# A change to a kernel

A Trainium2 kernel in raw Bass. Each change is traced through the code before it is run; then its result is given, and at the end why.

## The inputs

From the reference program:

~~~python
kernel_name = 'mk_gnn_preln_d1_gnn_r8_0f360e'
_drawn_inputs = setup_inputs
def setup_inputs(seed: int=0):
    np.random.seed(seed)
    _w = jnp.asarray
    def _rec_inputs():
        import jax
        import jax.numpy as jnp
        _gk = jax.random.key(seed)
        x = -0.0009044 + 1 * jax.random.normal(jax.random.fold_in(_gk, 1), (12500, 16), jnp.float32)
        src = jax.random.randint(jax.random.fold_in(_gk, 2), (400000,), 0, 12500, jnp.int32)
        dst = jnp.minimum((12500 * jax.random.uniform(jax.random.fold_in(_gk, 3), (400000,)) ** 2.0).astype(jnp.int32), 99999)
        _o = jnp.argsort(dst, stable=True)
        src = src[_o]
        dst = dst[_o]
        edge_attr_64 = -2.32664e-05 + 0.999985 * jax.random.normal(jax.random.fold_in(_gk, 12), (400000, 64), jnp.float32)
        edge_weight1 = jax.random.uniform(jax.random.fold_in(_gk, 13), (400000, 1), jnp.float32, 0.0, 1)
        return (x, src, dst, edge_attr_64, edge_weight1)
    x, src, dst, edge_attr_64, edge_weight1 = _rec_inputs()
    def _L0_gnn_setup():
        import jax, jax.numpy as jnp
        import numpy as np
        N_NODES = 12500
        N_EDGES = 800000
        H = 16
        RF_DIM = 64
        key = jax.random.key(seed)
        ks = jax.random.split(key, 7)
        feat = jax.random.normal(ks[0], (N_NODES, H), dtype=jnp.float32)
        review_feat = jax.random.normal(ks[1], (N_EDGES, RF_DIM), dtype=jnp.float32)
        edge_w = jax.random.uniform(ks[2], (N_EDGES, 1), dtype=jnp.float32)
        src_idx = jax.random.randint(ks[3], (N_EDGES,), 0, N_NODES, dtype=jnp.int32)
        dst_idx = jax.random.randint(ks[4], (N_EDGES,), 0, N_NODES, dtype=jnp.int32)
        b1 = float(np.sqrt(6.0 / (H + H)))
        W_node = jax.random.uniform(ks[5], (H, H), minval=-b1, maxval=b1, dtype=jnp.float32)
        b2 = float(np.sqrt(6.0 / (H + RF_DIM)))
        W_review = jax.random.uniform(ks[6], (H, RF_DIM), minval=-b2, maxval=b2, dtype=jnp.float32)
        return {'feat': feat, 'review_feat': review_feat, 'edge_w': edge_w, 'src_idx': src_idx, 'dst_idx': dst_idx, 'W_node': W_node, 'W_review': W_review}
    _L0_gnn_all = _L0_gnn_setup()
    _L0_gnn_in = {k: v for k, v in _L0_gnn_all.items() if k in ('W_node', 'W_review')}
    del _L0_gnn_all
    return {'x': x, 'src': src, 'dst': dst, 'edge_attr_64': edge_attr_64, 'edge_weight1': edge_weight1, 'L0_gnn_W_node': _L0_gnn_in['W_node'], 'L0_gnn_W_review': _L0_gnn_in['W_review']}
def setup_inputs(seed=0):
    import zlib
    import numpy as np
    out = dict(_drawn_inputs(seed))
    spreads = {}
    factors = {}
    for name, (base, spread) in spreads.items():
        noise = np.random.default_rng([zlib.crc32(name.encode()), seed]).standard_normal(out[name].shape)
        drawn = base * np.exp(spread * noise) if base else spread * noise
        out[name] = jnp.asarray(drawn.astype(out[name].dtype))
    for name, factor in factors.items():
        out[name] = (out[name] * factor).astype(out[name].dtype)
    return out
~~~

## The kernel

This version passes the check below. Parts that the changes do not touch are left out, as marked.

~~~python
from contextlib import ExitStack
import concourse.bass as bass
from concourse import mybir
ALU = mybir.AluOpType
ACT = mybir.ActivationFunctionType
AX = mybir.AxisListType
F32 = mybir.dt.float32
I32 = mybir.dt.int32
F16 = mybir.dt.float16
U8 = mybir.dt.uint8
P = 128
J = 5
GROUP = J * P
WINDOW = 64
EPS = 1e-5
BANK = 512
LISTS = 125
CHUNK = 25 * P
GATHERED = 10
SORTED = 15
GROUPS = LISTS // J
CHUNKS = 98
NA = 4
LOW = NA * P
STEPS = 16
RANKS = P // STEPS
WIDTH = (4, 6, 7, 7, 7, 8, 8, 8, 8, 8, 8, 8, 7, 7, 6, 5)
BACK = (12.0, 10.0, 12.0, 13.0, 12.0, 14.5, 15.0, 15.5, 16.25, 17.5, 17.0, 16.5, 15.0, 16.0, 14.0, 13.0)
WIDEST = 8
COPIES = [sum(w > WIDEST // 2 for w in WIDTH[:x]) for x in range(STEPS + 1)]
FOLD = WIDEST // 2
SHIFT = 2 * NA
ROUNDS_SRC = 12
def start_of(j):
    x = j // RANKS
    return int(min(max((49 * (2 * j + 1)) / 128 - BACK[x], 0) // 1, CHUNKS - NA * WIDTH[x]))
START = [start_of(j) for j in range(P)]
BLOCKS = STEPS // 2
COLS = 2 * RANKS
HOT = COLS * LISTS + 4
SCALE = 8192.0
ROUNDER = float(3 << 22)
RS = 5
RP = 8
RH = 4
SUMS = [[]] + [list(range(25 * (x - 1) // 15, 25 * x // 15)) for x in range(1, STEPS)]
REST = GATHERED * GROUPS - SORTED * STEPS
PER_PHASE = STEPS + GROUPS
def step_of(g):
    return [y for y in range(STEPS) if g in SUMS[y]][0]
def place_p(x, last):
    return min(x, REST if last else x) + sum(len(SUMS[y]) for y in range(x))
def place_s(g, last):
    x = step_of(g)
    return min(x + 1, REST if last else x + 1) + g
def bass_gnn_preln(
# ... lines 57 to 60 left out
    edge_attr: bass.AP,
    edge_weight: bass.AP,
    w_node: bass.AP,
    w_review: bass.AP,
    out: bass.AP,
):
    N, H = x.shape
    E, R = edge_attr.shape
    F = R + H
    FS = R + 2 * H
    C = LISTS
    NP = N // C
    TILES = E // P
    NG = TILES // J
    NQ = GATHERED * GROUPS
    NSG = SORTED * GROUPS
    QT = GATHERED * LISTS
    NPAD = CHUNKS * P
    assert E == C * CHUNK and TILES == (GATHERED + SORTED) * LISTS and N == C * NP
    assert N <= NPAD <= N + WINDOW and REST > 0
    h_ext = nc.dram_tensor("h_ext", (2 * NPAD, H), F32, kind="Internal").ap()
    low_dram = nc.dram_tensor("low_dram", (1, SORTED * P * LISTS + 4), F16, kind="Internal").ap()
    base_dram = nc.dram_tensor("base_dram", (2, NG), F32, kind="Internal").ap()
    BLOCK = 32
    QB = NPAD // (4 * BLOCK)
    ROUNDS = 7
    RB = QB // ROUNDS
    LAST = (N - 3 * QB * BLOCK) // BLOCK
    REST_ROWS = N - (3 * QB + LAST) * BLOCK
    assert QB == ROUNDS * RB and 0 < REST_ROWS and QB - RB < LAST < QB
    def by_blocks(dram, sbuf, low, high):
        for q in range(4):
            end = high if q < 3 else min(high, LAST)
            first = q * QB
            yield (dram[(first + low) * BLOCK:(first + end) * BLOCK, :].rearrange("(k p) f -> p k f", p=BLOCK),
                   sbuf[q * BLOCK:(q + 1) * BLOCK, low:end, :])
        if high == QB:
            yield (dram[N - REST_ROWS:N, :], sbuf[3 * BLOCK:3 * BLOCK + REST_ROWS, LAST, :])
    with ExitStack() as ctx:
        def sb(name, shape, dt=F32):
            return ctx.enter_context(nc.sbuf_tensor(name, shape, dt))
        def sem(name):
            return ctx.enter_context(nc.semaphore(name))
        acc_raw = sb("acc", [P, N + WINDOW])
        acc = acc_raw[0:FS, :]
        base_row = acc_raw[FS:FS + 1, 0:NG].bitcast(I32)
        rel_t = sb("rel_t", [P, TILES])
        wgt_t = sb("wgt_t", [P, TILES])
        idx_t = sb("idx_t", [P, QT], I32)
        pos_t = sb("pos_t", [P, SORTED, GROUPS, J + 1], F16)
        digit0 = sb("digit0", [C, SORTED, P], F16)
        digit_now = sb("digit_now", [C, SORTED, P], F16)
        table = sb("table", [P, 2, CHUNKS, H], F16)
        ident = sb("ident", [P, P])
        mask = sb("mask", [C, WIDEST, P], U8)
        low_all = sb("low_all", [P, 2, HOT], F16)
        big = sb("big", [P, 2 * NA * HOT // 2 + P * H])
        masked = sb("masked", [C, RANKS, FOLD, H])
        hot = big[:, 0:NA * HOT].bitcast(F16).rearrange("p (k a n) -> p k a n", k=2, a=NA)
        found_h = big[0:C, NA * HOT:NA * HOT + P * H].rearrange("p (j f) -> p j f", f=H)
        src_f = big[0:C, 0:CHUNK]
# ... lines 122 to 128 left out
        out_sb = big[:, at + QB * H:at + 2 * QB * H].rearrange("p (k f) -> p k f", f=H)
        turned_back = big[:, NA * HOT:NA * HOT + 2 * RB * BLOCK].rearrange("p (i k f) -> p i k f", i=2, f=BLOCK)
        assert at + 2 * QB * H <= NA * HOT
        key_a = src_f[:, GATHERED * P:].rearrange("p (u j) -> p u j", j=P)
        by_rank_raw = sb("by_rank", [P, LISTS * H])
        by_rank = by_rank_raw[:].bitcast(F16).rearrange("p (i f l) -> p i f l", i=2, f=H)
        key_b = by_rank_raw[0:C, 0:SORTED * P].rearrange("p (u j) -> p u j", j=P)
        node = wgt_f[:, 0:SORTED * P].rearrange("p (u j) -> p u j", j=P)
        temp = dst_f[:, 0:SORTED * P].rearrange("p (u j) -> p u j", j=P)
        low_sb = by_rank_raw[:, 0:SORTED * LISTS // 2 + 1].bitcast(F16)[:, 0:SORTED * LISTS].rearrange("p (u l) -> p u l", l=LISTS)
        mid = sb("mid", [P, RS * J * (FS + WINDOW + WINDOW // 2)])
        vals_s = mid[:, 0:RS * J * FS].rearrange("p (s j f) -> p s j f", s=RS, f=FS)
        sel_s = mid[:, RS * J * FS:RS * J * (FS + WINDOW)].rearrange("p (s j w) -> p s j w", s=RS, w=WINDOW)
        hit_s = mid[:, RS * J * (FS + WINDOW):].bitcast(F16).rearrange("p (s j w) -> p s j w", s=RS, w=WINDOW)
        x_sb = mid[0:C, 0:NP * H].rearrange("p (i f) -> p i f", f=H)
        xc = mid[0:C, NP * H:2 * NP * H].rearrange("p (i f) -> p i f", f=H)
        sq = mid[0:C, 2 * NP * H:3 * NP * H].rearrange("p (i f) -> p i f", f=H)
        vals_p = sb("vals_p", [P, RP, J, F])
        sel_p = sb("sel_p", [P, RH, J, WINDOW])
        hit_p = sb("hit_p", [P, RH, J, WINDOW], F16)
        perm_raw = sb("perm", [P, RS * P * (J + 1) // 2])
        perm = perm_raw[:].bitcast(F16).rearrange("p (s e q) -> p s e q", s=RS, q=J + 1)
        h_rows = perm_raw[:, 0:CHUNKS * H]
        iota_i = sel_p[:, 0, 0:2, :].rearrange("p j w -> p (j w)").bitcast(I32)
        back_row = sel_p[:, 0, 2:4, :].rearrange("p j w -> p (j w)")
        start_row = sel_p[:, 3, 0:2, :].rearrange("p j w -> p (j w)")
        stat = sel_p[0:C, 1:3].rearrange("p s j w -> p (s j w)")[:, 0:4 * NP].rearrange("p (k i) -> p k i", k=4)
        iota = sb("iota", [P, P])
        edge_no = sb("edge_no", [P, P, J + 1], F16)
        own_i = sb("own_i", [P, NA], I32)
        own = sb("own", [P, NA])
        digit = sb("digit", [P, WIDEST], F16)
        width_row = sb("width_row", [P, P])
        top_row = sb("top_row", [P, P])
        zeros = sb("zeros", [P, H])
        ones = sb("ones", [P, P])
        w_rows = sb("w_rows", [H, FS])
        w_cols = sb("w_cols", [FS, BLOCK])
        span = sb("span", [C, 3, J])
        span_row = low_all[0:1].rearrange("p k n -> p (k n)").bitcast(F32)[:, 0:2 * NG].rearrange("p (k g) -> p k g", k=2)
        reach = sb("reach", [1, 4])
        reach_i = sb("reach_i", [1, 1], I32)
        over = sb("over", [P, 2])
        turn = sb("turn", [P, 8])
        turn_i = sb("turn_i", [1, 1], I32)
        count_p = sb("count_p", [P, 1])
        count_s = sb("count_s", [P, 1])
        h_only = sb("h_only", [P, 1])
        found = [ctx.enter_context(nc.psum_tensor(f"found{i}", [P, 2 * BANK], F32)) for i in range(2)]
        seg = [ctx.enter_context(nc.psum_tensor(f"seg{i}", [P, BANK], F32)) for i in range(2)]
        edge_h = [ctx.enter_context(nc.psum_tensor(f"edge_h{i}", [P, BANK], F32)) for i in range(2)]
        HP = J * 2 * H
        turn_bank = [found[0][:, 0:BANK], found[0][:, BANK:2 * BANK], found[1][:, 0:BANK], found[1][:, BANK:2 * BANK]]
# ... lines 182 to 186 left out
        w_in = sem("w_in")
# ... lines 188 to 205 left out
        turned = sem("turned")
        placed = sem("placed")
        low_stored = sem("low_stored")
        w_scaled = sem("w_scaled")
        w_placed = sem("w_placed")
        pass_open = sem("pass_open")
        begun_sp, begun_pool, begun_act, begun_dve, begun_pe = [sem(f"begun_{e}") for e in ("sp", "pool", "act", "dve", "pe")]
        next_step = sem("next_step")
        NEXT = 20
# ... lines 215 to 220 left out
        masked_low = sem("masked_low")
        masked_in = sem("masked_in")
        folded = sem("folded")
        chosen = sem("chosen")
        ranks_turned = sem("ranks_turned")
        rank_top = sem("rank_top")
        rank_in = sem("rank_in")
        perm_in = sem("perm_in")
        unsorted = sem("unsorted")
        h_placed = sem("h_placed")
        ea_s = [sem(f"ea_s{s}") for s in range(RS)]
        ea_p = [sem(f"ea_p{s}") for s in range(RP)]
        h_in = [sem(f"h_in{s}") for s in range(RP)]
        hit_s_in = sem("hit_s_in")
        hit_p_in = sem("hit_p_in")
        sel_s_in = sem("sel_s_in")
        sel_p_in = sem("sel_p_in")
        summed_s = sem("summed_s")
        summed_p = sem("summed_p")
        acc_step = sem("acc_step")
        over_found = sem("over_found")
        over_all = sem("over_all")
# ... lines 243 to 249 left out
        PARTS = 4
# ... lines 251 to 253 left out
        FIRST_REL = len(idx_parts)
        FIRST_WGT = FIRST_REL + len(tile_parts)
        FIRST_W = FIRST_WGT + len(tile_parts)
        FIRST_POS = FIRST_W + 1
        FIRST_LOW = FIRST_POS + len(rank_parts)
        TURNS = FIRST_LOW + len(rank_parts)
        HALF_F = H // 2
        def groups_ahead(x):
            return SUMS[x + 2] if x + 2 < STEPS else SUMS[x + 2 - STEPS]
        def groups_unsorted(x):
            return SUMS[x + 1] if x + 1 < STEPS else []
        def seg_p(x):
            return seg[x % 2][0:F, 0:WINDOW]
        def seg_s(g):
            x = step_of(g)
            n = 1 + g - SUMS[x][0]
            return seg[x % 2][0:FS, n * WINDOW:(n + 1) * WINDOW]
        def edge_of(g):
            x = step_of(g)
            n = g - SUMS[x][0]
            return edge_h[(x + 1) % 2][:, n * HP:(n + 1) * HP]
        def passes_on(eng):
            eng.wait_ge(reach_done, 1)
            return eng.value_load(reach_i[0:1, 0:1], min_val=1, max_val=ROUNDS_SRC * (N // WINDOW + 1))
        @block.sync
        def _(sp):
            sp.dma_start(x_sb, x.rearrange("(p i) f -> p i f", p=C)).then_inc(x_in, 16)
            sp.dma_start(src_i.rearrange("p (u e) -> p u e", e=P), src.rearrange("(u p e) -> p u e", p=C, e=P)).then_inc(src_in, 16)
            sp.dma_start(dst_i, dst.rearrange("(c e) -> c e", c=C)).then_inc(dst_in, 16)
            sp.dma_start(wgt_f, edge_weight.rearrange("(c e) o -> c (e o)", c=C)).then_inc(wgt_in, 16)
            sp.dma_start(w_rows[:, 0:R], w_review).then_inc(w_in, 16)
            sp.dma_start(w_rows[:, R:F], w_node).then_inc(w_in, 16)
            sp.dma_start(w_rows[:, F:FS], w_node).then_inc(w_in, 16)
            sp.wait_ge(zeros_made, 1)
            for i in range(2):
                sp.dma_start(h_ext[i * NPAD + N:(i + 1) * NPAD, :], zeros[0:NPAD - N, :]).then_inc(h_second, 16)
            sp.dma_start(low_dram[:, SORTED * P * LISTS:], zeros[0:1, 0:2].bitcast(F16)).then_inc(low_stored, 16)
            sp.wait_ge(h_done, 1)
            sp.dma_start(h_ext[0:N, :].rearrange("(p i) f -> p i f", p=C), xc).then_inc(h_stored, 16)
            sp.dma_start(h_ext[NPAD:NPAD + N, :].rearrange("(p i) f -> p i f", p=C), xc).then_inc(h_second, 16)
            sp.wait_ge(span_done, 1)
            sp.dma_start(base_dram.rearrange("k (c s) -> c k s", c=C), span[:, 0:2, :]).then_inc(span_out, 16)
# ... lines 296 to 300 left out
            def load_low(u, b, slot):
                nc.sync.dma_start(low_all[:, slot, :], low_dram[:, bass.ds(u * (P * LISTS) + b * (COLS * LISTS), HOT)].to_broadcast([P, HOT])
                             ).then_inc(low_in[slot], 16)
            def load_s(u, g):
                rows = edge_attr[bass.ds((u + GATHERED) * (LISTS * P) + g * GROUP, GROUP), :]
                sp.dma_start(vals_s[:, g % RS, :, 0:R], rows.rearrange("(j e) f -> e j f", j=J)).then_inc(ea_s[g % RS], 16)
            def load_p(q, slot):
                rows = edge_attr[bass.ds(q * GROUP, GROUP), :]
                sp.dma_start(vals_p[:, slot, :, 0:R], rows.rearrange("(j e) f -> e j f", j=J)).then_inc(ea_p[slot], 16)
            end = sp.alloc_register("end_sp")
            sp.reg_mov(end, 1 << 20)
            with sp.Fori(0, end) as ps:
# ... lines 313 to 321 left out
                def low_ahead(u, x, next_u):
                    b = x // 2
                    sp.wait_ge(hot_in, ps * (SORTED * BLOCKS) + u * BLOCKS + b + 2)
                    sp.sem_inc(begun_sp, 1)
                    if b + 3 < BLOCKS:
                        load_low(u, b + 3, (b + 1) % 2)
                    else:
                        load_low(next_u, b + 3 - BLOCKS, (b + 1) % 2)
                def sums_p(q, x):
                    sp.wait_ge(summed_p, ps * NQ + q + 1)
                    sp.sem_inc(begun_sp, 1)
                    load_p(q + RP, x % RP)
                def sums_s(u, g):
                    sp.wait_ge(summed_s, ps * NSG + u * GROUPS + g + 1)
                    sp.sem_inc(begun_sp, 1)
                    if g + RS < GROUPS:
                        load_s(u, g + RS)
                    else:
                        load_s(u + 1, g + RS - GROUPS)
# ... lines 341 to 378 left out
        def _(pool):
            nc.gpsimd.memset(ident[:], 0.0).then_inc(ident_zero, 1)
            nc.gpsimd.memset(h_only[:], 1.0).then_inc(ident_zero, 1)
            pool.wait_ge(ident_zero, 2)
# ... lines 383 to 398 left out
            nc.gpsimd.memset(pos_t[:], 0.0).then_inc(made, 1)
            nc.gpsimd.memset(acc, 0.0).then_inc(acc_step, 1)
            pool.wait_ge(h_stored, 16)
            pool.wait_ge(placed, FIRST_REL)
            end = pool.alloc_register("end_pool")
            pool.reg_mov(end, 1 << 20)
# ... lines 405 to 420 left out
        def _(act):
            act.wait_ge(src_in, 16)
            nc.scalar.copy(src_f, src_i).then_inc(src_float, 1)
            act.wait_ge(var_done, 1)
            nc.scalar.activation(stat[:, 2, :], stat[:, 1, :], ACT.Sqrt, scale=1.0 / (SCALE * SCALE)).then_inc(std_done, 1)
            def place(n, dest, blocks):
                act.wait_ge(turned, n + 1)
                nc.scalar.copy(dest, turn_bank[n % 4][:, 0:blocks * C].rearrange("p (k c) -> p k c", c=C)).then_inc(placed, 1)
            act.wait_ge(made, 1)
            by_list = idx_t[:].rearrange("p (k c) -> p k c", c=C)
            for i, (k, m) in enumerate(idx_parts):
                place(i, by_list[:, k:k + m, :], m)
            rel_by_chunk = rel_t[:].rearrange("p (c k) -> p k c", c=C)
            for i, (k, m) in enumerate(tile_parts):
                place(FIRST_REL + i, rel_by_chunk[:, k:k + m, :], m)
            wgt_by_chunk = wgt_t[:].rearrange("p (c k) -> p k c", c=C)
            for i, (k, m) in enumerate(tile_parts):
                place(FIRST_WGT + i, wgt_by_chunk[:, k:k + m, :], m)
            act.wait_ge(turned, FIRST_W + 1)
            nc.scalar.copy(w_cols[:, 0:H], turn_bank[FIRST_W % 4][0:FS, 0:H]).then_inc(placed, 1)
            for i, (k, m) in enumerate(rank_parts):
                n = FIRST_POS + i
                act.wait_ge(turned, n + 1)
                nc.scalar.copy(pos_t[:, k:k + m, :, 0:J],
                               turn_bank[n % 4][:, 0:m * C].rearrange("p (k g q) -> p k g q", g=GROUPS, q=J)).then_inc(placed, 1)
            for i, (k, m) in enumerate(rank_parts):
                place(FIRST_LOW + i, low_sb[:, k:k + m, :], m)
            act.wait_ge(placed, TURNS)
            nc.scalar.dma_start(low_dram[0:1, 0:SORTED * P * LISTS].rearrange("o (u j l) -> (o j) u l", u=SORTED, l=LISTS), low_sb
                                ).then_inc(low_stored, 16)
# ... lines 451 to 461 left out
            with act.Fori(0, end) as ps:
                def weigh(sel, hit, tile):
                    for j in range(J):
                        last = nc.scalar.activation(sel[:, j, :], hit[:, j, :], ACT.Copy, scale=wgt_t[:, bass.ds(tile + j, 1)])
                    return last
                def sel_of_p(q, x):
                    act.wait_ge(hit_p_in, ps * NQ + q + 1)
                    weigh(sel_p[:, x % RH], hit_p[:, x % RH], q * J).then_inc(sel_p_in, 1)
                def sel_of_s(u, g):
                    act.wait_ge(hit_s_in, ps * NSG + u * GROUPS + g + 1)
                    weigh(sel_s[:, g % RS], hit_s[:, g % RS], u * LISTS + (QT + g * J)).then_inc(sel_s_in, 1)
                def place_h(u, g):
                    act.wait_ge(unsorted, ps * NSG + u * GROUPS + SUMS[step_of(g)][-1] + 1)
                    nc.scalar.copy(vals_s[:, g % RS, :, R:FS],
                                   edge_of(g).rearrange("p (q f) -> p q f", f=2 * H)).then_inc(h_placed, 1)
                def round_ranks(u):
                    for i in range(2):
                        act.wait_ge(ranks_turned, ps * (2 * SORTED) + u * 2 + i + 1)
                        nc.scalar.copy(by_rank[:, 0, i * HALF_F:(i + 1) * HALF_F, :],
                                       found[i][:].rearrange("p (f l) -> p f l", l=P)[:, :, 0:C]).then_inc(rank_top, 1)
                act.wait_ge(pass_open, ps + 1)
                act.wait_ge(h_back, ps * 16 + 16)
                nc.scalar.copy(table[:, 0].rearrange("p k f -> p (k f)"), h_rows).then_inc(top_done, 1)
                sel_of_p(0, 0)
                sel_of_p(1, 1)
# ... lines 487 to 512 left out
        def _(dve):
            steps = [0]
            def link(ins):
                steps[0] += 1
                ins.then_inc(chain, 1)
                dve.wait_ge(chain, steps[0])
# ... lines 519 to 524 left out
            link(nc.vector.tensor_reduce(stat[:, 0, :], sq, AX.X, ALU.add))
            nc.vector.tensor_scalar(stat[:, 1, :], stat[:, 0, :], 1.0 / H, EPS, ALU.mult, ALU.add).then_inc(var_done, 1)
            dve.wait_ge(std_done, 1)
            link(nc.vector.reciprocal(stat[:, 3, :], stat[:, 2, :]))
            nc.vector.scalar_tensor_tensor(out=xc, in0=xc, scalar=0.0,
                                           in1=stat[:, 3, :].unsqueeze(2).to_broadcast([C, NP, H]),
                                           op0=ALU.max, op1=ALU.mult).then_inc(h_done, 1)
            dve.wait_ge(dst_in, 16)
            link(nc.vector.tensor_scalar(dst_f, dst_i, float(N), None, ALU.min))
            by_group = dst_f.rearrange("c (s e) -> c s e", s=J)
            link(nc.vector.tensor_reduce(span[:, 0, :], by_group, AX.X, ALU.min))
            link(nc.vector.tensor_reduce(span[:, 2, :], by_group, AX.X, ALU.max))
            nc.vector.tensor_tensor(span[:, 1, :], span[:, 2, :], span[:, 0, :], ALU.subtract).then_inc(span_done, 1)
            nc.vector.tensor_tensor(by_group, by_group, span[:, 0, :].unsqueeze(2).to_broadcast([C, J, GROUP]),
                                    ALU.subtract).then_inc(rel_done, 1)
            dve.wait_ge(w_in, 48)
            nc.vector.tensor_scalar(w_rows[:, R:FS], w_rows[:, R:FS], 1.0 / SCALE, None, ALU.mult).then_inc(w_scaled, 1)
            dve.wait_ge(made, 1)
            dve.wait_ge(src_float, 1)
            link(nc.vector.tensor_copy(iota[:], iota_i))
            link(nc.vector.scalar_tensor_tensor(out=key_a, in0=key_a, scalar=float(P),
                                                in1=iota[0:C, :].unsqueeze(1).to_broadcast([C, SORTED, P]),
                                                op0=ALU.mult, op1=ALU.add))
            here, there = key_a, key_b
            width = 2
            while width <= P:
# ... lines 551 to 578 left out
            link(nc.vector.tensor_scalar(reach[:, 1:2], reach[:, 1:2], 1.0, None, ALU.add))
            dve.wait_ge(turned, FIRST_W)
            link(nc.vector.tensor_scalar(node, key_a, 1.0 / P, 0.5 / P - 0.5, ALU.mult, ALU.add))
            link(nc.vector.tensor_scalar(node, node, ROUNDER, None, ALU.add))
            link(nc.vector.tensor_scalar(node, node, ROUNDER, None, ALU.subtract))
            nc.vector.scalar_tensor_tensor(out=key_b, in0=node, scalar=float(-P), in1=key_a, op0=ALU.mult, op1=ALU.add).then_inc(pos_done, 1)
            dve.wait_ge(pos_done, 1)
            link(nc.vector.tensor_tensor(node, node, start_row[0:C, :].unsqueeze(1).to_broadcast([C, SORTED, P]), ALU.subtract))
# ... lines 587 to 590 left out
            link(nc.vector.tensor_scalar(temp, temp, ROUNDER, None, ALU.subtract))
            nc.vector.scalar_tensor_tensor(out=key_a, in0=temp, scalar=float(-LOW), in1=node, op0=ALU.mult, op1=ALU.add).then_inc(low_done, 1)
            nc.vector.tensor_copy(digit0[:], temp)
            link(nc.vector.tensor_copy(digit_now[:], temp))
            nc.vector.tensor_copy(own[:], own_i[:])
            nc.vector.tensor_copy(digit[:], iota[:, 0:WIDEST])
            link(nc.vector.tensor_copy(edge_no[:], iota[:].unsqueeze(2).to_broadcast([P, P, J + 1])))
            dve.wait_ge(placed, TURNS)
            def hot_column(k, a):
                return nc.vector.tensor_scalar(hot[:, k, a, :], low_all[:, k, :], own[:, a:a + 1], None, ALU.is_equal)
# ... lines 601 to 606 left out
            with dve.Fori(0, end) as ps:
                def make_hot(u, x):
                    b = x // 2 + 1
                    if x % 2 == 0:
                        ahead = ps * (SORTED * BLOCKS // 2 * 16) + u * (BLOCKS // 2 * 16) + (b // 2 * 16 + 16)
                        dve.wait_ge(low_in[b % 2], ahead)
                        hot_column(b % 2, 0)
                        hot_column(b % 2, 1)
                    else:
                        hot_column(b % 2, 2)
                        hot_column(b % 2, 3).then_inc(hot_in, 1)
                def mark(u):
                    nc.vector.tensor_tensor(mask[:], digit_now[:, bass.ds(u, 1), :].rearrange("p o j -> p (o j)").unsqueeze(1).to_broadcast([C, WIDEST, P]),
                                            digit[0:C, :].unsqueeze(2).to_broadcast([C, WIDEST, P]), ALU.is_equal).then_inc(mask_in, 1)
                def masks_of(x, low, high):
                    return mask[:, low:high, x * RANKS:(x + 1) * RANKS].rearrange("p b j -> p j b").unsqueeze(3).to_broadcast([C, RANKS, high - low, H])
                def rows_of(x, low, high):
                    return found[x % 2][0:C, :].rearrange("p (j b f) -> p j b f", j=RANKS, f=H)[:, :, low:high, :]
                def mask_low(u, x):
                    before = ps * (SORTED * STEPS) + u * STEPS + x
                    dve.wait_ge(found_in, before + 1)
                    if x == 0:
                        dve.wait_ge(mask_in, ps * SORTED + u + 1)
                    dve.wait_ge(chosen, before)
                    nc.vector.tensor_tensor(masked[:], rows_of(x, 0, FOLD), masks_of(x, 0, FOLD), ALU.mult).then_inc(masked_low, 1)
                def copy_high(u, x):
                    if WIDTH[x] == FOLD:
                        return
                    dve.wait_ge(masked_low, ps * (SORTED * STEPS) + u * STEPS + (x + 1))
                    dve.sem_inc(begun_dve, 1)
                    nc.vector.copy_predicated(masked[:, :, 0:WIDTH[x] - FOLD, :], masks_of(x, FOLD, WIDTH[x]), rows_of(x, FOLD, WIDTH[x])).then_inc(masked_in, 1)
                def fold_four(u, x):
                    if WIDTH[x] == FOLD:
                        dve.wait_ge(masked_low, ps * (SORTED * STEPS) + u * STEPS + (x + 1))
                    else:
                        dve.wait_ge(masked_in, ps * (SORTED * COPIES[STEPS]) + u * COPIES[STEPS] + COPIES[x + 1])
                    nc.vector.tensor_tensor(masked[:, :, 0:2, :], masked[:, :, 0:2, :], masked[:, :, 2:4, :], ALU.add).then_inc(folded, 1)
                def fold_two(u, x):
                    dve.wait_ge(folded, ps * (SORTED * STEPS) + u * STEPS + (x + 1))
                    nc.vector.tensor_tensor(found_h[:, x * RANKS:(x + 1) * RANKS, :], masked[:, :, 0, :], masked[:, :, 1, :], ALU.add).then_inc(chosen, 1)
                def find_hits(hit, tile):
                    return nc.vector.tensor_tensor(hit, iota[:, 0:WINDOW].unsqueeze(1).to_broadcast([P, J, WINDOW]),
                                                   rel_t[:, bass.ds(tile, J)].unsqueeze(2).to_broadcast([P, J, WINDOW]), ALU.is_equal)
                def hits_p(q, x):
                    find_hits(hit_p[:, x % RH], q * J).then_inc(hit_p_in, 1)
                def hits_s(u, g):
                    find_hits(hit_s[:, g % RS], u * LISTS + (QT + g * J)).then_inc(hit_s_in, 1)
                def make_perm(u, g):
                    nc.vector.tensor_tensor(perm[:, g % RS], edge_no[:],
                                            pos_t[:, bass.ds(u, 1), g, :].to_broadcast([P, P, J + 1]),
                                            ALU.is_equal).then_inc(perm_in, 1)
                def add_p(q, x, before):
                    base = dve.value_load(base_row[0:1, bass.ds(q, 1)], min_val=0, max_val=N)
                    dve.wait_ge(summed_p, ps * NQ + q + 1)
                    dve.wait_ge(acc_step, before)
                    window = acc[0:F, bass.ds(base, WINDOW)]
                    nc.vector.scalar_tensor_tensor(out=window, in0=seg_p(x),
                                                   scalar=count_p[0:F, 0:1], in1=window, op0=ALU.mult, op1=ALU.add).then_inc(acc_step, 1)
                def add_s(u, g, before):
                    base = dve.value_load(base_row[0:1, bass.ds(u * GROUPS + (NQ + g), 1)], min_val=0, max_val=N)
                    dve.wait_ge(summed_s, ps * NSG + u * GROUPS + SUMS[step_of(g)][-1] + 1)
                    dve.wait_ge(acc_step, before)
                    window = acc[:, bass.ds(base, WINDOW)]
                    nc.vector.scalar_tensor_tensor(out=window, in0=seg_s(g),
                                                   scalar=count_s[0:FS, 0:1], in1=window, op0=ALU.mult, op1=ALU.add).then_inc(acc_step, 1)
                def split_ranks(u):
                    for i in range(2):
                        dve.wait_ge(ranks_turned, ps * (2 * SORTED) + u * 2 + i + 1)
                        dve.wait_ge(rank_top, ps * (2 * SORTED) + u * 2 + i + 1)
                        fs = slice(i * HALF_F, (i + 1) * HALF_F)
                        nc.vector.tensor_tensor(by_rank[:, 1, fs, :],
                                                found[i][:].rearrange("p (f l) -> p f l", l=P)[:, :, 0:C],
                                                by_rank[:, 0, fs, :], ALU.subtract).then_inc(rank_in, 1)
                dve.wait_ge(top_done, ps + 1)
                nc.vector.tensor_tensor(table[:, 1].rearrange("p k f -> p (k f)"), h_rows,
                                        table[:, 0].rearrange("p k f -> p (k f)"), ALU.subtract).then_inc(table_done, 1)
                added = ps * NG + 1
                hits_p(0, 0)
                hits_p(1, 1)
# ... lines 686 to 708 left out
                with dve.Fori(0, SORTED - 1) as t:
                    added_t = dve.snap(ps * NG + t * PER_PHASE + (STEPS + 1))
                    u = t + 1
                    def add_of_p(x):
                        if SUMS[x]:
                            dve.wait_ge(summed_s, ps * NSG + t * GROUPS + SUMS[x][-1] + 1)
                            dve.sem_inc(begun_dve, 1)
                        add_p((t + 1) * STEPS + x, x, added_t + place_p(x, False))
                    def add_of_s(x, n):
                        if n < len(SUMS[x]):
                            add_s(t, SUMS[x][n], added_t + place_s(SUMS[x][n], False))
                    mark(u)
                    for step in range(STEPS):
                        if step:
                            mask_low(u, step - 1)
                            copy_high(u, step - 1)
                        make_hot(u, step)
                        if step:
                            fold_four(u, step - 1)
                        if step:
                            add_of_p(step - 1)
                            fold_two(u, step - 1)
                        for g in groups_unsorted((step + 1) % STEPS):
                            make_perm(t if step + 1 < STEPS else t + 1, g)
                        if step:
                            add_of_s(step - 1, 0)
                        hits_p((t + 1) * STEPS + (step + 2), step + 2)
# ... lines 736 to 746 left out
                    split_ranks(u)
                added = ps * NG + (STEPS + 1 + (SORTED - 1) * PER_PHASE)
                u = SORTED - 1
                nxt = [1]
                def after(ins):
                    nxt[0] += 1
                    ins.then_inc(next_step, 1)
                    dve.wait_ge(next_step, ps * NEXT + nxt[0])
                    dve.sem_inc(begun_dve, 1)
                for step in range(STEPS + 1):
                    if step:
                        if SUMS[step - 1]:
                            dve.wait_ge(summed_s, ps * NSG + u * GROUPS + SUMS[step - 1][-1] + 1)
                            dve.sem_inc(begun_dve, 1)
                        if step - 1 < REST:
                            add_p(SORTED * STEPS + step - 1, step - 1, added + place_p(step - 1, True))
                        for g in SUMS[step - 1]:
                            add_s(u, g, added + place_s(g, True))
                    if step + 1 < STEPS:
                        for g in groups_unsorted(step + 1):
# ... lines 767 to 777 left out
                    if step == 4:
# ... lines 779 to 789 left out
                        after(nc.vector.tensor_scalar(turn[:, 4:5], turn[:, 0:1], -2.0, None, ALU.mult))
                        after(nc.vector.tensor_scalar(turn[:, 5:6], turn[:, 6:7], -2000.0, -2.0, ALU.mult, ALU.add))
                        after(nc.vector.tensor_scalar(top_row[:], width_row[:], turn[:, 5:6], None, ALU.add))
                        after(nc.vector.tensor_scalar(digit_now[:], digit0[:], turn[0:C, 4:5], None, ALU.add))
                        after(nc.vector.tensor_tensor(beyond, digit_now[:], top_row[0:C, :].unsqueeze(1).to_broadcast([C, SORTED, P]), ALU.is_lt))
                        after(nc.vector.scalar_tensor_tensor(out=digit_now[:], in0=beyond, scalar=100.0, in1=digit_now[:], op0=ALU.mult, op1=ALU.add))
                    if step == STEPS - 2:
                        dve.wait_ge(hit_s_in, ps * NSG + NSG)
                        dve.wait_ge(hit_p_in, ps * NQ + NQ)
                        after(nc.vector.tensor_scalar(rel_t[:], rel_t[:], turn[:, 3:4], None, ALU.subtract))
                dve.wait_ge(acc_step, ps * NG + NG + 1)
                after(nc.vector.tensor_copy(count_p[:], turn[:, 6:7]))
                after(nc.vector.tensor_tensor(count_s[:], turn[:, 6:7], h_only[:], ALU.max))
                after(nc.vector.tensor_scalar(base_row, base_row, turn[FS:FS + 1, 3:4], float(N), ALU.add, ALU.min))
                assert nxt[0] == NEXT, nxt
                dve.wait_ge(x_again, ps * (16 * 5) + 16 * 5)
                dve.sem_inc(pass_open, 1)
                dve.wait_ge(reach_done, ps + 1)
                dve.sem_inc(begun_dve, 1)
                dve.reg_load(end, reach_i[0:1, 0:1])
            for r in range(ROUNDS):
                dve.wait_ge(product, r + 1)
                back = turned_back[:, r % 2]
                if r >= 2:
                    dve.wait_ge(out_done, r - 1)
                nc.vector.transpose(back.rearrange("p k f -> p (k f)"), result[r][:, 0:RB * BLOCK]).then_inc(back_done, 1)
                dve.wait_ge(back_done, r + 1)
                blocks = slice(r * RB, (r + 1) * RB)
# ... lines 818 to 820 left out
        def _(pe):
            pe.wait_ge(ident_done, 1)
            turns = [0]
            def turn_blocks(tiles):
                n = turns[0]
                turns[0] += 1
                if n >= 4:
                    pe.wait_ge(placed, n - 3)
                for q, tile in enumerate(tiles):
                    last = nc.tensor.transpose(turn_bank[n % 4][:, q * C:(q + 1) * C], tile, ident[0:C, 0:C])
                last.then_inc(turned, 1)
            pe.wait_ge(src_float, 1)
            for k, m in idx_parts:
                turn_blocks([src_f[:, (k + q) * P:(k + q + 1) * P] for q in range(m)])
            pe.wait_ge(rel_done, 1)
            for k, m in tile_parts:
                turn_blocks([dst_f[:, (k + q) * P:(k + q + 1) * P] for q in range(m)])
            pe.wait_ge(wgt_in, 16)
            for k, m in tile_parts:
                turn_blocks([wgt_f[:, (k + q) * P:(k + q + 1) * P] for q in range(m)])
            pe.wait_ge(w_scaled, 1)
            pe.wait_ge(placed, FIRST_W - 3)
            nc.tensor.transpose(turn_bank[FIRST_W % 4][0:FS, 0:H], w_rows[:], ident[0:H, 0:H]).then_inc(turned, 1)
            turns[0] += 1
            pe.wait_ge(pos_done, 1)
            for k, m in rank_parts:
                turn_blocks([key_b[:, k + q, :] for q in range(m)])
            pe.wait_ge(low_done, 1)
            for k, m in rank_parts:
                turn_blocks([key_a[:, k + q, :] for q in range(m)])
            pe.wait_ge(placed, TURNS)
            end = pe.alloc_register("end_pe")
            pe.reg_mov(end, 1 << 20)
            with pe.Fori(0, end) as ps:
# ... lines 855 to 872 left out
                def turn_ranks(u):
                    for i in range(2):
                        pe.wait_ge(chosen, ps * (SORTED * STEPS) + u * STEPS + STEPS)
                        for f in range(HALF_F):
                            last = nc.tensor.transpose(found[i][:, f * P:f * P + C], found_h[:, :, i * HALF_F + f], ident[0:C, 0:C])
                        last.then_inc(ranks_turned, 1)
                def unsort(u, g):
                    pe.wait_ge(perm_in, ps * NSG + u * GROUPS + g + 1)
                    for q in range(J):
                        last = nc.tensor.matmul(edge_of(g)[:, q * 2 * H:(q + 1) * 2 * H], perm[:, g % RS, :, q],
                                                by_rank[:, :, :, g * J + q].rearrange("p i f -> p (i f)"), start=True, stop=True)
                    last.then_inc(unsorted, 1)
                def sum_p(q, turn_of_slot, x):
                    pe.wait_ge(sel_p_in, ps * NQ + q + 1)
                    slot = x % RP
                    in_pass = -(-(NQ - slot) // RP)
                    pe.wait_ge(ea_p[slot], ps * (in_pass * 16) + turn_of_slot * 16 + 16)
                    pe.wait_ge(h_in[slot], ps * (in_pass * J * 16) + turn_of_slot * (J * 16) + J * 16)
                    for j in range(J):
                        last = nc.tensor.matmul(seg_p(x), vals_p[:, slot, j, :], sel_p[:, x % RH, j, :],
                                                start=(j == 0), stop=(j == J - 1))
                    last.then_inc(summed_p, 1)
                def sum_s(u, g):
                    pe.wait_ge(sel_s_in, ps * NSG + u * GROUPS + g + 1)
                    pe.wait_ge(ea_s[g % RS], ps * (NSG // RS * 16) + u * (GROUPS // RS * 16) + (g // RS * 16 + 16))
                    pe.wait_ge(h_placed, ps * NSG + u * GROUPS + g + 1)
                    for j in range(J):
                        last = nc.tensor.matmul(seg_s(g), vals_s[:, g % RS, j, :], sel_s[:, g % RS, j, :],
                                                start=(j == 0), stop=(j == J - 1))
                    last.then_inc(summed_s, 1)
                def bank_free(before, x, last):
                    if x >= 2:
                        added = (place_s(SUMS[x - 2][-1], last) if SUMS[x - 2] else place_p(x - 2, last)) + 1
                        pe.wait_ge(acc_step, before + added)
                pe.wait_ge(pass_open, ps + 1)
                pe.wait_ge(table_done, ps + 1)
                for step in range(STEPS):
                    look_up(0, step)
                    if step >= 2:
                        pe.wait_ge(acc_step, ps * NG + (1 + step - 1))
                    sum_p(step, step // RP, step)
                turn_ranks(0)
# ... lines 915 to 930 left out
                for step in range(STEPS):
# ... lines 932 to 938 left out
                    if step == 2:
                        pe.wait_ge(over_found, ps + 1)
                        nc.tensor.matmul(found[0][:, 0:1], ones[0:C, :], over[0:C, 0:1], start=True, stop=True).then_inc(over_all, 1)
                pe.wait_ge(reach_done, ps + 1)
                pe.sem_inc(begun_pe, 1)
                pe.reg_load(end, reach_i[0:1, 0:1])
            loops = passes_on(pe)
            pe.wait_ge(acc_step, loops * NG + 1)
            for r in range(ROUNDS):
                for q in range(4):
# ... lines 949 to 953 left out
_INS = ["x", "src", "dst", "edge_attr_64", "edge_weight1", "L0_gnn_W_node", "L0_gnn_W_review"]
_OUTS = [((12500, 16), "float32")]
def kernel(**inputs):
# ... lines 957 to 962 left out
    for name in _INS:
        a = _np.ascontiguousarray(inputs[name])
        arrays[f"in_{name}_dram"] = a
        args.append(nc.dram_tensor(f"in_{name}_dram", a.shape, _mybir.dt.from_np(a.dtype), kind="ExternalInput").ap())
    for i, (shape, dtype) in enumerate(_OUTS):
        dt = _mybir.dt.from_np(_np.dtype(dtype))
        args.append(nc.dram_tensor(f"out_{i}_dram", shape, dt, kind="ExternalOutput").ap())
# ... lines 970 to 974 left out
~~~

## The check

Each version is built for the chip and then run in the instruction-level simulator with its race detector on. The run must end, and the outputs must be finite and agree with the reference within bounds. A version can fail by a data race, a semaphore race, a deadlock, NaN or inf, wrong values, a read of memory that it has not written, or a refusal by the build. The simulator fills memory that was never written with NaN and refuses most reads of bytes that still belong to an earlier tile.

## Change 1, to the kernel above

~~~diff
--- before.py
+++ after.py
@@ -67,7 +67,6 @@
     N, H = x.shape
     E, R = edge_attr.shape
     F = R + H
-    FS = R + 2 * H
     C = LISTS
     NP = N // C
     TILES = E // P
@@ -101,9 +100,10 @@
             return ctx.enter_context(nc.sbuf_tensor(name, shape, dt))
         def sem(name):
             return ctx.enter_context(nc.semaphore(name))
+        ROW_PART = 96
         acc_raw = sb("acc", [P, N + WINDOW])
-        acc = acc_raw[0:FS, :]
-        base_row = acc_raw[FS:FS + 1, 0:NG].bitcast(I32)
+        acc = acc_raw[0:F, :]
+        base_row = acc_raw[ROW_PART:ROW_PART + 1, 0:NG].bitcast(I32)
         rel_t = sb("rel_t", [P, TILES])
         wgt_t = sb("wgt_t", [P, TILES])
         idx_t = sb("idx_t", [P, QT], I32)
@@ -136,13 +136,13 @@
         node = wgt_f[:, 0:SORTED * P].rearrange("p (u j) -> p u j", j=P)
         temp = dst_f[:, 0:SORTED * P].rearrange("p (u j) -> p u j", j=P)
         low_sb = by_rank_raw[:, 0:SORTED * LISTS // 2 + 1].bitcast(F16)[:, 0:SORTED * LISTS].rearrange("p (u l) -> p u l", l=LISTS)
-        mid = sb("mid", [P, RS * J * (FS + WINDOW + WINDOW // 2)])
-        vals_s = mid[:, 0:RS * J * FS].rearrange("p (s j f) -> p s j f", s=RS, f=FS)
-        sel_s = mid[:, RS * J * FS:RS * J * (FS + WINDOW)].rearrange("p (s j w) -> p s j w", s=RS, w=WINDOW)
-        hit_s = mid[:, RS * J * (FS + WINDOW):].bitcast(F16).rearrange("p (s j w) -> p s j w", s=RS, w=WINDOW)
+        mid = sb("mid", [P, RS * J * (F + WINDOW + WINDOW // 2)])
+        vals_s = mid[:, 0:RS * J * F].rearrange("p (s j f) -> p s j f", s=RS, f=F)
+        sel_s = mid[:, RS * J * F:RS * J * (F + WINDOW)].rearrange("p (s j w) -> p s j w", s=RS, w=WINDOW)
+        hit_s = mid[:, RS * J * (F + WINDOW):].bitcast(F16).rearrange("p (s j w) -> p s j w", s=RS, w=WINDOW)
         x_sb = mid[0:C, 0:NP * H].rearrange("p (i f) -> p i f", f=H)
         xc = mid[0:C, NP * H:2 * NP * H].rearrange("p (i f) -> p i f", f=H)
-        sq = mid[0:C, 2 * NP * H:3 * NP * H].rearrange("p (i f) -> p i f", f=H)
+        sq = by_rank_raw[0:C, 0:NP * H].rearrange("p (i f) -> p i f", f=H)
         vals_p = sb("vals_p", [P, RP, J, F])
         sel_p = sb("sel_p", [P, RH, J, WINDOW])
         hit_p = sb("hit_p", [P, RH, J, WINDOW], F16)
@@ -162,8 +162,8 @@
         top_row = sb("top_row", [P, P])
         zeros = sb("zeros", [P, H])
         ones = sb("ones", [P, P])
-        w_rows = sb("w_rows", [H, FS])
-        w_cols = sb("w_cols", [FS, BLOCK])
+        w_rows = sb("w_rows", [H, F])
+        w_cols = sb("w_cols", [F, BLOCK])
         span = sb("span", [C, 3, J])
         span_row = low_all[0:1].rearrange("p k n -> p (k n)").bitcast(F32)[:, 0:2 * NG].rearrange("p (k g) -> p k g", k=2)
         reach = sb("reach", [1, 4])
@@ -227,6 +227,7 @@
         rank_in = sem("rank_in")
         perm_in = sem("perm_in")
         unsorted = sem("unsorted")
+        top_placed = sem("top_placed")
         h_placed = sem("h_placed")
         ea_s = [sem(f"ea_s{s}") for s in range(RS)]
         ea_p = [sem(f"ea_p{s}") for s in range(RP)]
@@ -267,7 +268,7 @@
         def seg_s(g):
             x = step_of(g)
             n = 1 + g - SUMS[x][0]
-            return seg[x % 2][0:FS, n * WINDOW:(n + 1) * WINDOW]
+            return seg[x % 2][0:F, n * WINDOW:(n + 1) * WINDOW]
         def edge_of(g):
             x = step_of(g)
             n = g - SUMS[x][0]
@@ -283,7 +284,6 @@
             sp.dma_start(wgt_f, edge_weight.rearrange("(c e) o -> c (e o)", c=C)).then_inc(wgt_in, 16)
             sp.dma_start(w_rows[:, 0:R], w_review).then_inc(w_in, 16)
             sp.dma_start(w_rows[:, R:F], w_node).then_inc(w_in, 16)
-            sp.dma_start(w_rows[:, F:FS], w_node).then_inc(w_in, 16)
             sp.wait_ge(zeros_made, 1)
             for i in range(2):
                 sp.dma_start(h_ext[i * NPAD + N:(i + 1) * NPAD, :], zeros[0:NPAD - N, :]).then_inc(h_second, 16)
@@ -437,7 +437,7 @@
             for i, (k, m) in enumerate(tile_parts):
                 place(FIRST_WGT + i, wgt_by_chunk[:, k:k + m, :], m)
             act.wait_ge(turned, FIRST_W + 1)
-            nc.scalar.copy(w_cols[:, 0:H], turn_bank[FIRST_W % 4][0:FS, 0:H]).then_inc(placed, 1)
+            nc.scalar.copy(w_cols[:, 0:H], turn_bank[FIRST_W % 4][0:F, 0:H]).then_inc(placed, 1)
             for i, (k, m) in enumerate(rank_parts):
                 n = FIRST_POS + i
                 act.wait_ge(turned, n + 1)
@@ -472,8 +472,8 @@
                     weigh(sel_s[:, g % RS], hit_s[:, g % RS], u * LISTS + (QT + g * J)).then_inc(sel_s_in, 1)
                 def place_h(u, g):
                     act.wait_ge(unsorted, ps * NSG + u * GROUPS + SUMS[step_of(g)][-1] + 1)
-                    nc.scalar.copy(vals_s[:, g % RS, :, R:FS],
-                                   edge_of(g).rearrange("p (q f) -> p q f", f=2 * H)).then_inc(h_placed, 1)
+                    nc.scalar.copy(vals_s[:, g % RS, :, R:F],
+                                   edge_of(g).rearrange("p (q i f) -> p q i f", i=2, f=H)[:, :, 0, :]).then_inc(top_placed, 1)
                 def round_ranks(u):
                     for i in range(2):
                         act.wait_ge(ranks_turned, ps * (2 * SORTED) + u * 2 + i + 1)
@@ -537,8 +537,8 @@
             nc.vector.tensor_tensor(span[:, 1, :], span[:, 2, :], span[:, 0, :], ALU.subtract).then_inc(span_done, 1)
             nc.vector.tensor_tensor(by_group, by_group, span[:, 0, :].unsqueeze(2).to_broadcast([C, J, GROUP]),
                                     ALU.subtract).then_inc(rel_done, 1)
-            dve.wait_ge(w_in, 48)
-            nc.vector.tensor_scalar(w_rows[:, R:FS], w_rows[:, R:FS], 1.0 / SCALE, None, ALU.mult).then_inc(w_scaled, 1)
+            dve.wait_ge(w_in, 32)
+            nc.vector.tensor_scalar(w_rows[:, R:F], w_rows[:, R:F], 1.0 / SCALE, None, ALU.mult).then_inc(w_scaled, 1)
             dve.wait_ge(made, 1)
             dve.wait_ge(src_float, 1)
             link(nc.vector.tensor_copy(iota[:], iota_i))
@@ -668,7 +668,11 @@
                     dve.wait_ge(acc_step, before)
                     window = acc[:, bass.ds(base, WINDOW)]
                     nc.vector.scalar_tensor_tensor(out=window, in0=seg_s(g),
-                                                   scalar=count_s[0:FS, 0:1], in1=window, op0=ALU.mult, op1=ALU.add).then_inc(acc_step, 1)
+                                                   scalar=count_s[0:F, 0:1], in1=window, op0=ALU.mult, op1=ALU.add).then_inc(acc_step, 1)
+                def add_low(u, g):
+                    dve.wait_ge(top_placed, ps * NSG + u * GROUPS + g + 1)
+                    parts = edge_of(g).rearrange("p (q i f) -> p q i f", i=2, f=H)
+                    nc.vector.tensor_tensor(vals_s[:, g % RS, :, R:F], parts[:, :, 1, :], vals_s[:, g % RS, :, R:F], ALU.add).then_inc(h_placed, 1)
                 def split_ranks(u):
                     for i in range(2):
                         dve.wait_ge(ranks_turned, ps * (2 * SORTED) + u * 2 + i + 1)
@@ -723,6 +727,8 @@
                             mask_low(u, step - 1)
                             copy_high(u, step - 1)
                         make_hot(u, step)
+                        for g in SUMS[step]:
+                            add_low(t, g)
                         if step:
                             fold_four(u, step - 1)
                         if step:
@@ -754,6 +760,9 @@
                     dve.wait_ge(next_step, ps * NEXT + nxt[0])
                     dve.sem_inc(begun_dve, 1)
                 for step in range(STEPS + 1):
+                    if step < STEPS:
+                        for g in SUMS[step]:
+                            add_low(u, g)
                     if step:
                         if SUMS[step - 1]:
                             dve.wait_ge(summed_s, ps * NSG + u * GROUPS + SUMS[step - 1][-1] + 1)
@@ -800,7 +809,7 @@
                 dve.wait_ge(acc_step, ps * NG + NG + 1)
                 after(nc.vector.tensor_copy(count_p[:], turn[:, 6:7]))
                 after(nc.vector.tensor_tensor(count_s[:], turn[:, 6:7], h_only[:], ALU.max))
-                after(nc.vector.tensor_scalar(base_row, base_row, turn[FS:FS + 1, 3:4], float(N), ALU.add, ALU.min))
+                after(nc.vector.tensor_scalar(base_row, base_row, turn[ROW_PART:ROW_PART + 1, 3:4], float(N), ALU.add, ALU.min))
                 assert nxt[0] == NEXT, nxt
                 dve.wait_ge(x_again, ps * (16 * 5) + 16 * 5)
                 dve.sem_inc(pass_open, 1)
@@ -840,7 +849,7 @@
                 turn_blocks([wgt_f[:, (k + q) * P:(k + q + 1) * P] for q in range(m)])
             pe.wait_ge(w_scaled, 1)
             pe.wait_ge(placed, FIRST_W - 3)
-            nc.tensor.transpose(turn_bank[FIRST_W % 4][0:FS, 0:H], w_rows[:], ident[0:H, 0:H]).then_inc(turned, 1)
+            nc.tensor.transpose(turn_bank[FIRST_W % 4][0:F, 0:H], w_rows[:], ident[0:H, 0:H]).then_inc(turned, 1)
             turns[0] += 1
             pe.wait_ge(pos_done, 1)
             for k, m in rank_parts:
~~~

### Trace

1. Hunks in order.
- `FS` (96) is removed; `F` = 64 + 16 = 80 remains.
- `acc` shrinks to partitions 0:80; `base_row` stays on partition 96 through `ROW_PART`.
- `mid` shrinks from 25·192 = 4800 to 25·176 = 4400 floats; `vals_s`, `sel_s`, `hit_s` move; `sq` moves from `mid` to `by_rank_raw[0:C, 0:1600]`.
- `w_rows` becomes [16, 80], `w_cols` [80, 32].
- New semaphore `top_placed`.
- `seg_s` uses partitions 0:80.
- The third weight DMA on `w_in` is dropped.
- The ACT copy into `w_cols` uses 0:80.
- `place_h` copies only half `i=0` of `edge_of(g)` and increments `top_placed`.
- DVE waits `w_in` ≥ 32 and scales `w_rows[:, 64:80]`.
- `add_s` uses `count_s[0:80]`; new `add_low` on DVE reads `edge_h` half `i=1`, adds into `vals_s`, increments `h_placed`.
- `add_low(t, g)` is called in the main loop after `make_hot`; `add_low(u, g)` at the top of each step of the last phase.
- The `base_row` update reads `turn[96:97]`; the PE transpose writes 0:80.

2. Layout. `x_sb` takes floats 0:1600 of `mid`, `xc` 1600:3200, both within 4400. `vals_s` is 0:2000, `sel_s` 2000:3600, `hit_s` 3600:4400, which is 1600 fp16 = 5·5·64. `by_rank_raw` has 125·16 = 2000 floats, so `sq` (1600) fits. SBUF use falls.

3. Does `sq` collide with `key_b` or `low_sb` in `by_rank_raw`? `sq` is read by `link(nc.vector.tensor_reduce(stat[:, 0, :], sq, ...))`, and DVE waits on `chain` for it. `key_b` is first written by the later DVE sort, after that link. `low_sb` is written by ACT behind `turned`, which follows `low_done`. The write of `sq` lies in lines 519 to 524, left out. The link closes the printed side.

4. `w_in`: two DMAs of 16 give 32, and the wait is 32, the full count. The scale covers 64:80, the `w_node` columns. `base_row` on 96 keeps the former partition. Arithmetically, fp16 high plus fp16 remainder summed in fp32 replaces two rows against a doubled `w_node`, an equal product. The final matmul (949 to 953) is left out; the diff removes every use of `FS`, so it uses whole views or `F`.

5. Operands of `add_low`: one PSUM input `parts[:, :, 1, :]` of shape [128, 5, 16], one SBUF input and an SBUF fp32 output of the same shape, all from partition 0. The Trainium skill, PSUM — Partial Sum Buffer, allows a VectorE instruction one PSUM tensor input. Legal. `vals_s[..., 64:80]` is written by ACT under that name before the read: `dve.wait_ge(top_placed, ps * NSG + u * GROUPS + g + 1)`.

6. Counts. `top_placed` and `h_placed` each get one increment per group from one engine, in rising `g`: 25 per `u`, 14·25 + 25 = 375 = `NSG` per pass. `sum_s` waits `h_placed` ≥ the same number as before. No semaphore race appears.

7. Bank sharing between ACT and DVE. `SUMS`: x=1 → [0], x=2 → [1, 2], x=3 → [3, 4], x=4 → [5], x=5 → [6, 7], x=15 → range(23, 25) = [23, 24]. `HP` = 160. `edge_of(1)` is `edge_h[1][:, 0:160]`, `edge_of(2)` is `edge_h[1][:, 160:320]`: one bank, all 128 partitions. `place_h` for both waits on the same value, `unsorted` ≥ base + `SUMS[2][-1]` + 1 = base + 3, so ACT may run `place_h(t, 2)` straight after `place_h(t, 1)`. `add_low(t, 1)` waits only `top_placed` ≥ base + 2, that is `place_h(t, 1)`. Is the DVE read of `edge_h[1]` columns 16:32, 48:64 and on ordered against the ACT read of columns 160:320? Before it in DVE order stand `mask_low`, `copy_high`, `make_hot` with waits on `found_in`, `chosen`, `masked_low`, `low_in`; none counts ACT copies. Indirectly, `found_in` for step 1 comes from PE look-up 1, and PE could carry `place_h(t, 2)` through `h_placed` ≥ base + 3, which now needs `add_low(t, 2)`, issued after `add_low(t, 1)`. PE's `sel_s_in` wait for group 1 comes after its own look-up 1 only if placed so; the PE and ACT call order (487 to 512, 915 to 938) is left out. In the other direction `place_h(t, 2)` has no printed wait on DVE's `add_low(t, 1)`. The passing code writes last-of-step waits such as `SUMS[step_of(g)][-1] + 1` in `place_h` and `add_s` for banks shared by a step; `add_low` uses `g + 1`. The Trainium skill, PSUM — Partial Sum Buffer, states that a ScalarE read with a VectorE read on one bank and quadrant collides, disjoint columns included. So ACT and DVE reach `edge_h[1]` unordered at step 2, and again on each two-group step (3, 5, 6, …, 15), in every `t` and in the last phase.

8. PE writes against the new reader. `edge_h[(x+1)%2]` is rewritten by `unsort` for step x+2, which waits `perm_in`. In DVE order `make_perm` for `groups_unsorted(step + 1)` = `SUMS[step + 2]` is issued in the same step after `add_low` for `SUMS[step]`, and PE's `sum_s` for step x waits `h_placed`, now raised at completion of the DVE read. Whether `unsort` of step x+2 follows `sum_s` of step x on PE is in the left-out lines; `h_placed` still marks the last reader of the bank, so whatever guard rested on it holds. If an ACT-side signal alone guarded it, a second conflict would arise; here `unsort` also waits `perm_in`, from a `make_perm` issued after `add_low`.

9. Deadlock. `add_low(t, g)` at step x needs `place_h`, hence `unsort` of `SUMS[x]`, hence `perm_in`, issued by DVE at step x−2 (group 0 at step 15 of the prior round, or the first phase). PE work between may wait on `acc_step` through `bank_free` for step x−2 or x−3, whose adds DVE issues at step x−1 or earlier. `fold_two(u, step - 1)` and `add_of_p(step - 1)` now come after `add_low`; a cycle through `chosen` needs `unsort` of `SUMS[x]` to stand behind a wait on `chosen` for step x−1, while `groups_unsorted(x)` = `SUMS[x + 1]` suggests it is issued at PE step x−1. In the last phase `add_low` for step x precedes the adds of step x−1, which PE needs only at step x+1. No cycle shows on the printed lines.

10. Slots of `vals_s`: the DMA `load_s` writes columns 0:64, `add_low` columns 64:80, disjoint bytes. Reuse of slot `g % 5` by ACT is as before, and the DVE write precedes `sum_s` through `h_placed`.

11. Weighing. Layout, counts and values hold; a deadlock is possible only through unseen order. The printed fault is the unordered ACT read in `place_h(0, 2)` and DVE read in `add_low(0, 1)` of bank `edge_h[1]`, first met at `t` = 0, step 2. The version is expected to fail with a PSUM bank conflict, a data race.

Verdict before the run: it fails with a data race (chance of passing: 22 in 100).

### Result

The version failed with a data race.

~~~text
PsumBankConflict: PSUM bank conflict (core 0): DVE READ(edge_h1) and the earlier Activation READ(edge_h1) both use PSUM bank 7, partitions 0-31, and nothing orders them: the earlier instruction is Activation instruction #163 and engine DVE is only synchronized with Activation instructions through #162.
Prior Instruction I-6329 : ACT TensorCopy wait:S[unsorted]>=R[Activation_tmp_6166] out=[dt.float32@mid_set+864:[[4400, 128], [80, 5], [1, 16]]] in=[dt.float32@edge_h1_set+160:[[512, 128], [32, 5], [1, 16]]]  update:S[top_placed]++1
Current Instruction I-9102 : DVE TensorTensor wait:S[top_placed]>=R[DVE_tmp_9099] out=[dt.float32@mid_set+464:[[4400, 128], [80, 5], [1, 16]]] in=[dt.float32@edge_h1_set+16:[[512, 128], [32, 5], [1, 16]], dt.float32@mid_set+464:[[4400, 128], [80, 5], [1, 16]]] op=AluOpType.add  update:S[h_placed]++1
~~~

## Trying a fix

Step 7 found this. ACT `I-6329` reads `edge_h1_set+160` for group 2; DVE `I-9102` reads `edge_h1_set+16` for group 1, synchronized through Activation #162, not #163. `add_low` must wait for the step's last `top_placed` increment; this one definition serves both call sites.

~~~diff
--- before.py
+++ after.py
@@ -671,5 +671,5 @@
                                                    scalar=count_s[0:F, 0:1], in1=window, op0=ALU.mult, op1=ALU.add).then_inc(acc_step, 1)
                 def add_low(u, g):
-                    dve.wait_ge(top_placed, ps * NSG + u * GROUPS + g + 1)
+                    dve.wait_ge(top_placed, ps * NSG + u * GROUPS + SUMS[step_of(g)][-1] + 1)
                     parts = edge_of(g).rearrange("p (q i f) -> p q i f", i=2, f=H)
                     nc.vector.tensor_tensor(vals_s[:, g % RS, :, R:F], parts[:, :, 1, :], vals_s[:, g % RS, :, R:F], ALU.add).then_inc(h_placed, 1)
~~~

Every ACT read of a step's `edge_h` bank now precedes every DVE read there. The next use of that bank needs `perm_in` from a `make_perm` issued after `add_low`, so the reverse order holds. Counts and space stay unchanged. The wait is stricter, so a deadlock is possible if left-out ACT calls put a DVE-dependent wait between two `place_h` calls of one step. Likely they stand together, and passing outweighs that risk. Chance of passing: 78 in 100.

The patched version passed the check.

The run confirms that the longer wait clears the reported conflict and that no deadlock or race follows in the simulator; the version was not run on a chip. The patch cures the fault and gives up overlap of the first group's add with ACT's second copy. The cause says "for group 2" and "for group 1"; the printed offsets also fit groups 12 and 11, or 22 and 21. "Likely they stand together" guessed at left-out lines.

## Why change 1 failed

The rule comes from the Trainium skill, PSUM — Partial Sum Buffer: two engines on one bank and quadrant at once collide, read against read and disjoint columns included. In the original kernel ACT was the only printed reader of `edge_of(g)`. A chip would be harmed whenever the two reads overlap: that page reports status 1004 and wrong data for colliding readers, less of it for smaller footprints (not run here).

The trace in hindsight. Step 7 decided it, and step 11 ranked it first; the message prints neither `t` nor the step. One detail of step 7 is false: it names `edge_h[1]` for every two-group step, but `edge_of` uses `edge_h[(x + 1) % 2]`, so the odd ones (3, 5, 9, 11, 15) share `edge_h[0]`; the conflict there is of the same kind. Step 7 rested partly on the left-out call order of ACT and PE; the message settles that no indirect wait orders the pair. Steps 3 and 4 rested on left-out lines (the write of `sq`, the final matmul), and step 9 guessed where `unsort` is issued. The patched version differs only in the `top_placed` wait, so in the simulator none of these is a second fault: no further race, no deadlock, and values within the bounds.

To carry over. When a change adds a second engine as reader of a PSUM bank that holds several groups side by side, check that each pair of accesses by two engines to the same bank and quadrant is ordered, in either direction, directly or through a chain of waits. A wait that counts only the other engine's access for its own group leaves that engine's later accesses, for the neighbouring groups, unordered, unless something else orders them.
